# A change to a kernel

A Trainium2 kernel in raw Bass. Each change is traced through the code before it is run; then its result is given, and at the end why.

## The inputs

From the reference program:

~~~python
kernel_name = 'mk_adj_preln_d4_adj_r2_af1c97'
~~~

The reference program's inputs, by name, type and shape:

~~~text
x: float32 [1354, 256]
adj: float32 [1354, 1354]
L0_gnn_weight: float32 [256, 256]
L0_gnn_learnable_diag_1: float32 [256]
L0_gnn_bias: float32 [256]
L1_gnn_W_sa: float32 [256, 256]
L1_gnn_a_sa: float32 [1, 512]
L1_gnn_W_gcnb: float32 [256, 256]
L1_gnn_b_gcnb: float32 [256]
L1_gnn_Wa: float32 [1, 512]
L1_gnn_ba: float32 [1]
L1_gnn_Wb: float32 [1, 512]
L1_gnn_bb: float32 [1]
L2_gnn_W_stack: float32 [2, 256, 512]
L3_gnn_W1: float32 [256, 64]
L3_gnn_W2: float32 [64, 64]
L3_gnn_W3: float32 [256, 64]
L3_gnn_U1: float32 [2, 256, 256]
L3_gnn_U2: float32 [2, 256, 256]
L3_gnn_U3: float32 [2, 256, 256]
L3_gnn_gamma: float32 [256]
L3_gnn_beta: float32 [256]
~~~

## The kernel

This version passes the check below. Parts that the changes do not touch are left out, as marked.

~~~python
from contextlib import ExitStack
import concourse.bass as bass
from concourse import mybir
F32 = mybir.dt.float32
F32R = mybir.dt.float32r
U32 = mybir.dt.uint32
ALU = mybir.AluOpType
ACT = mybir.ActivationFunctionType
AX = mybir.AxisListType
P = 128
N = 1354
NT = -(-N // P)
NP = NT * P
# ... lines 14 to 18 left out
SLOPE = 0.01
P_NUC = 0.9
RT = 4
# ... lines 22 to 25 left out
COARSE_BITS = {"A0": 5, "A1": 8}
ACT_TILES = 4
DVE_TILES = NT - ACT_TILES
PJ = {name: NT * k for k, name in enumerate(["L0", "L1", "L2a", "L2b", "L3s", "L3q", "L3a"])}
GA = {name: NT * k for k, name in enumerate(["L0", "L1b", "L1a", "L2a", "L2b", "L3s", "L3t", "A0", "A1"])}
SCO = {name: NT * k for k, name in enumerate(["L2a", "L2b", "A0", "A1"])}
MSK = {name: NT * k for k, name in enumerate(["L1a", "L2a", "L2b"])}
KEEP = {name: NT * k for k, name in enumerate(["A0", "A1"])}
WPREP = {name: k + 1 for k, name in enumerate(["L0", "L1", "L1r", "L2a", "L2b", "L3s", "L3u", "L3q", "L3a"])}
NORM = {name: k + 1 for k, name in enumerate(["L0", "L1", "L2", "L3", "end"])}
def wait(eng, sem, value):
    if isinstance(value, int) and value <= 0:
        return
    eng.wait_ge(sem, value)
def pipeline(eng, *steps, peel=3, first=0, ring=2):
    def turn(t, place, static):
        for lag, step in steps:
            if static and not 0 <= t - lag < NT:
                continue
            step(t - lag, (place - lag) % ring)
    for t in range(first, peel):
        turn(t, t % ring, True)
    if peel < NT:
        assert (NT - peel) % ring == 0
        with eng.Fori(peel, NT - ring + 1, ring) as t:
            for k in range(ring):
# ... lines 52 to 57 stand in the diff
def build(nc, x, adjT, w0, d0, b0, w_sa, a_sa, w_gc, b_gc, wa, ba, wb, bb, w_l2, w1, w2, w3, u1, u2, u3, gamma,
          beta, out):
    with ExitStack() as ctx:
        def sb(name, shape, dt=F32, at=ctx):
            return at.enter_context(nc.sbuf_tensor(name, shape, dt))
        def sem(name):
            return ctx.enter_context(nc.semaphore(name))
# ... lines 65 to 67 left out
        FH = sb("feat_hi", [P, NT, D + 2], F32R)
# ... lines 69 to 71 left out
        TMP = sb("tmp", [P, NP])
# ... lines 73 to 79 left out
        stats = sb("stats", [P, NT, 6])
        mv = sb("mean_var", [P, NT, 2])
        var = sb("var_eps", [P, NT])
# ... lines 83 to 94 stand in the diff
        flag_i = sb("flag_int", [1, 3], U32)
        vab = sb("vab", [P, NT, 3])
        tab = sb("tab", [P, NT, 2])
        bab = sb("bab", [P, 2])
        d1 = sb("d1", [P, KB])
        hT_H = SH[:, 0, 0:KB * RT, :].rearrange("p (k r) i -> p k r i", k=KB)
        hT_L = SL[:, 0, 0:KB * RT, :].rearrange("p (k r) i -> p k r i", k=KB)
        rows_in = TMP[:, 0:RT * D].rearrange("p (r d) -> p r d", r=RT)
        raw = TMP[:, 0:KB * 520].rearrange("p (k n) -> p k n", k=KB)
        strip = TMP[:, :].rearrange("p (j i) -> p j i", j=NT)
        expt = [Y[:, :, :].rearrange("p t d -> p (t d)")[:, b * NP:(b + 1) * NP] for b in range(2)]
        l1_strip = [*expt, TMP[:, :]]
        with ExitStack() as scope:
            AT = sb("adj_t", [P, NT, NP], F32, scope)
            with ExitStack() as s1:
                F2H = sb("feat2_hi", [P, NT, D + 2], F32R, s1)
                F2L = sb("feat2_lo", [P, NT, D + 2], F32R, s1)
                SLB = sb("s_left", [P, NP], F32, s1)
# ... lines 113 to 119 left out
            with ExitStack() as s2:
                TH = sb("whs_t_hi", [P, 4, NP], F32R, s2)
                TL = sb("whs_t_lo", [P, 4, NP], F32R, s2)
# ... lines 123 to 131 left out
        with ExitStack() as scope:
            E = sb("e_rows", [P, NT, N], F32, scope)
            with ExitStack() as s4:
                TQH = sb("qk_t_hi", [P, 2, NP], F32R, s4)
# ... lines 136 to 142 stand in the diff
            VQL = sb("wqk_lo", [P, KB, D], F32R, scope)
            UA = sb("u_rows_a", [P, NT, D], F32, scope)
            ET2 = sb("kept_tile", [P, NP], F32, scope)
            gam = sb("gamma_bcast", [P, D], F32, scope)
            bet = sb("beta_bcast", [P, D], F32, scope)
# ... lines 148 to 150 left out
        OUT = [ctx.enter_context(nc.psum_tensor(f"out{b}", [P, BANK], F32)) for b in range(2)]
        pbank = [[SC[:, 0:BANK], SC[:, BANK:2 * BANK], SC[:, 2 * BANK:]],
                 [OUT[0][:, :], OUT[1][:, :], TP[:, 2 * BANK:]]]
        TPS = TP[:, 0:NP].rearrange("p (j i) -> p j i", j=NT)
# ... lines 155 to 161 stand in the diff
        var_ready, std_ready, norm_ready = sem("var_ready"), sem("std_ready"), sem("norm_ready")
        h_rows = sem("h_made")
        staged = sem("rows_staged")
        turned = sem("rows_turned")
        turn_hi, turn_lo = sem("turn_hi"), sem("turn_lo")
        projected = sem("projected")
        proj_hi, proj_read = sem("proj_hi"), sem("proj_read")
        strip_hi, strip_lo = sem("strip_hi"), sem("strip_lo")
        gathered, gather_read = sem("gathered"), sem("gather_read")
        q_staged, scored, maxed, exped = (sem(n) for n in ("q_staged", "scored", "maxed", "exped"))
        strip_turned, masked, kept = sem("strip_turned"), sem("masked"), sem("kept")
        z_summed, scored_z, e_raw = sem("z_summed"), sem("lrelu_made"), sem("e_raw")
# ... lines 174 to 180 stand in the diff
        second_look = {name: sem(f"second_look_{name}") for name in KEEP}
        raised = sem("raised")
        pads = sem("pads")
        col_sums = sem("col_sums")
        dve_done = sem("dve_done")
        fin, x_beta = sem("final_rows"), sem("x_plus_beta")
        dve_lead, dve_mid, dve_tail, dve_seq = (sem(n) for n in ("dve_lead", "dve_mid", "dve_tail", "dve_seq"))
        fin_a = sem("final_scaled")
# ... lines 189 to 191 left out
        def jrows(tile):
            return tile[:, 0:NP].rearrange("p (j i) -> p j i", j=NT)
        def turned_bank(b):
            return TP[:, BANK * b:BANK * b + D].rearrange("p (k i) -> p k i", k=KB)
        def turned_width(t, r):
            if r % 2:
                return t * P - P, 2 * P
            if isinstance(t, int) and t == NT - 1:
# ... lines 200 to 205 left out
        def cols(t):
            return bass.ds(t * P, P)
        @block.sync
        def _(sp):
# ... lines 210 to 219 left out
            sp.wait_ge(turned, PJ["L0"] + NT)
# ... lines 221 to 231 left out
            sp.wait_ge(strip_lo, GA["L2a"] + NT)
            sp.wait_ge(strip_hi, GA["L2a"] + NT)
            sp.dma_start(raw[:, :, 0:2 * D], w_rows(w_l2[1])).then_inc(ld_w, 16)
            sp.wait_ge(strip_lo, GA["L2b"] + NT)
            sp.wait_ge(strip_hi, GA["L2b"] + NT)
            sp.dma_start(raw[:, :, 0:D], w_rows(u1[0])).then_inc(ld_w, 16)
            sp.dma_start(raw[:, :, D:2 * D], w_rows(u2[0])).then_inc(ld_w, 16)
            sp.wait_ge(w_hi, WPREP["L3s"])
            sp.wait_ge(w_lo, WPREP["L3s"])
# ... lines 241 to 246 left out
            sp.wait_ge(strip_turned, SCO["A0"] + NT)
# ... lines 248 to 258 left out
        for name, count in (("L0", 1), ("L1", 6), ("L1r", 2), ("L2a", 1), ("L2b", 1), ("L3s", 2), ("L3u", 2),
# ... lines 260 to 263 left out
        def _(pool):
# ... lines 265 to 272 left out
            def lo_of_tmp(g0, src):
                def step(t, b):
                    wait(pool, strip_hi, g0 + t + 1)
                    wait(pool, gathered, g0 + t - 1)
                    pool.tensor_tensor(SL[:, b, :, :], jrows(src[t % 3 if len(src) == 3 else b]), SH[:, b, :, :].bitcast(F32),
                                       ALU.subtract).then_inc(strip_lo, 1)
                return step
            def stage_q(s0, kb, src_hi, src_lo, dst_hi, dst_lo):
                def step(t, b):
                    wait(pool, scored, s0 + t - 1)
                    pool.tensor_copy(dst_hi(b), src_hi[:, 0:kb, cols(t)])
                    pool.tensor_copy(dst_lo(b), src_lo[:, 0:kb, cols(t)]).then_inc(q_staged, 1)
                return step
            def q_l2(s0):
                return stage_q(s0, KB, TH, TL, lambda b: QH[:, b, :, :], lambda b: QL[:, b, :, :])
            def q_a(s0):
# ... lines 289 to 296 stand in the diff
                pool.tensor_tensor(
                    jrows(l1_strip[t % 3]), SLB[:, cols(t)].rearrange("p (a i) -> p a i", a=1).broadcast_to([P, NT, P]),
                    vab[:, :, 2:3].broadcast_to([P, NT, P]), ALU.add).then_inc(z_summed, 1)
            pool.wait_ge(proj_read, PJ["L1"] + NT)
            pool.wait_ge(proj_hi, PJ["L1"] + NT)
            pipeline(pool, (0, sum_z), (2, lo_of_tmp(GA["L1a"], l1_strip)), peel=NT)
            for name in ("L2a", "L2b"):
                pool.wait_ge(proj_read, PJ[name] + NT)
                pool.wait_ge(proj_hi, PJ[name] + NT)
                pipeline(pool, (0, q_l2(SCO[name])), (2, lo_of_tmp(GA[name], [TMP, TMP])))
            pool.wait_ge(masked, MSK["L2b"] + NT)
# ... lines 308 to 310 left out
            for name, pj in (("A0", "L3q"), ("A1", "L3a")):
                pool.wait_ge(proj_read, PJ[pj] + NT)
                pool.wait_ge(proj_hi, PJ[pj] + NT)
                pipeline(pool, (0, q_a(SCO[name])))
# ... lines 315 to 319 left out
        def _(act):
            def split_w(name, dst, src):
                act.wait_ge(raw_ready, WPREP[name])
# ... lines 323 to 327 left out
            def stage_norm(p0):
                def step(t, r):
                    wait(act, turned, p0 + t - 3)
                    act.activation(rows_in[:, r:r + 1, :], X[:, bass.ds(t, 1), :], ACT.Relu,
                                   bias=nmr[:, bass.ds(t, 1)], scale=rstd[:, bass.ds(t, 1)]).then_inc(staged, 1)
                return step
            def stage_copy(p0, src):
                def step(t, r):
                    wait(act, turned, p0 + t - 3)
                    act.activation(rows_in[:, r:r + 1, :], src[:, bass.ds(t, 1), :], ACT.Copy).then_inc(staged, 1)
                return step
            def turn(p0):
                def step(t, r):
                    wait(act, turned, p0 + t + 1)
                    wait(act, projected, p0 + t - 2 - r % 2)
                    act.activation(hT_H[:, :, r, :], turned_bank(r % 2), ACT.Copy).then_inc(turn_hi, 1)
                return step
            def evac(p0, *parts):
                def step(t, r):
                    wait(act, projected, p0 + t + 1)
                    ins = None
                    for part in parts:
                        done = part(t, r)
                        ins = ins if done is None else done
# ... lines 352 to 358 stand in the diff
                        ins = act.activation(dst(c, n)[:, which, :], src, ACT.Copy)
                    return ins if turned_products(t, r, banks) else None
                return part
            def copy_part(dst, bank, c0, n, scale=None):
                def part(t, r):
                    b = r % 2
                    if scale is None:
                        return act.activation(dst(t), pbank[b][bank][:, c0:c0 + n], ACT.Copy)
                    return act.activation(dst(t), pbank[b][bank][:, c0:c0 + n], ACT.Copy,
                                          scale=scale[:, bass.ds(t, 1)])
                return part
            def hi_of_adj(g0):
                def step(t, b):
                    wait(act, gathered, g0 + t - 1)
                    act.activation(SH[:, b, :, :], AT[:, :, cols(t)], ACT.Copy).then_inc(strip_hi, 1)
                return step
            def hi_of_tmp(g0, m0, src):
                def step(t, b):
                    wait(act, masked, m0 + t + 1)
                    wait(act, gathered, g0 + t - 1)
                    act.activation(SH[:, b, :, :], jrows(src[t % 3 if len(src) == 3 else b]), ACT.Copy).then_inc(strip_hi, 1)
                return step
            def exp_l2(s0):
                def step(t, b):
                    wait(act, maxed, s0 + t + 1)
                    wait(act, strip_turned, s0 + t - 1)
# ... lines 385 to 391 stand in the diff
            act.wait_ge(w_lo, WPREP["L0"])
            project_rows(PJ["L0"], stage_norm(PJ["L0"]), copy_part(lambda t: FH[:, bass.ds(t, 1), 0:D], 0, D, D))
            act.wait_ge(projected, PJ["L0"] + NT)
            act.wait_ge(ld_adj, 16 * NT)
            for t in range(2):
                hi_of_adj(GA["L0"])(t, t)
# ... lines 398 to 400 left out
            pipeline(act, (0, hi_of_adj(GA["L0"])), first=2)
            act.wait_ge(gathered, GA["L0"] + NT)
            root("L1")
            act.wait_ge(w_lo, WPREP["L1r"])
            project_rows(
                PJ["L1"], stage_norm(PJ["L1"]), copy_part(lambda t: FH[:, bass.ds(t, 1), 0:D + 2], 0, 0, D + 2),
                copy_part(lambda t: F2H[:, bass.ds(t, 1), 0:D], 1, 0, D),
# ... lines 408 to 420 stand in the diff
            root("L2")
            act.wait_ge(x_l1, 1)
            def norm_h(t, r=0):
                act.activation(H[:, bass.ds(t, 1), :], X[:, bass.ds(t, 1), :], ACT.Relu, bias=nmr[:, bass.ds(t, 1)],
                               scale=rstd[:, bass.ds(t, 1)]).then_inc(h_rows, 1)
            for name in ("L2a", "L2b"):
                if name == "L2b":
                    split_w("L2b", WH[:, :, 0:2 * D], raw[:, :, 0:2 * D])
                    act.wait_ge(gather_read, GA["L2a"] + NT)
                act.wait_ge(w_lo, WPREP[name])
                act.wait_ge(gathered, GA[name])
                project_rows(
                    PJ[name], stage_norm(PJ[name]) if name == "L2a" else stage_copy(PJ[name], H), copy_part(lambda t: FH[:, bass.ds(t, 1), 0:D], 0, 0, D),
                    turned_part(lambda c, n: TH[:, :, bass.ds(c, n)], 2),
                    before=[(1, norm_h)] if name == "L2a" else [])
                act.wait_ge(pads, 1)
                act.wait_ge(projected, PJ[name] + NT)
                pipeline(act, (0, exp_l2(SCO[name])), (1, hi_of_tmp(GA[name], MSK[name], [TMP, TMP])))
            act.wait_ge(gathered, GA["L2b"] + NT)
            act.wait_ge(adj_plus, 1)
            for t in range(2):
                hi_of_adj(GA["L3s"])(t, t)
            root("L3")
            each_tile(act, norm_h)
            pipeline(act, (0, hi_of_adj(GA["L3s"])), first=2)
            split_w("L3s", WH[:, :, 0:2 * D], raw[:, :, 0:2 * D])
            split_w("L3u", VH[:, :, :], raw[:, :, 0:2 * D])
            act.wait_ge(gather_read, GA["L3s"] + NT)
            act.wait_ge(gate_in, 2)
            act.wait_ge(w_lo, WPREP["L3u"])
            project_rows(
                PJ["L3s"], stage_copy(PJ["L3s"], UG), copy_part(lambda t: FH[:, bass.ds(t, 1), 0:D], 1, 0, D, rrow),
                copy_part(lambda t: G2H[:, bass.ds(t, 1), :], 1, D, D, rcol))
            act.wait_ge(projected, PJ["L3s"] + NT)
            pipeline(act, (0, hi_of_adj(GA["L3t"])))
            split_w("L3q", VQH[:, :, :], raw[:, :, 0:D])
            act.wait_ge(gather_read, GA["L3t"] + NT)
            act.wait_ge(w_lo, WPREP["L3q"])
            project_rows(
                PJ["L3q"], stage_copy(PJ["L3q"], H), lambda t, r: act.activation(FH[:, bass.ds(t, 1), 0:D], H[:, bass.ds(t, 1), :], ACT.Copy),
                turned_part(lambda c, n: TQH[:, :, bass.ds(c, n)], 1))
            def exp_a(s0):
                def step(t, b):
                    wait(act, maxed, s0 + t + 1)
                    act.activation(E[:, bass.ds(t, 1), :], [SC, TP][b][:, 0:N], ACT.Exp, bias=nmax[:, bass.ds(t, 1)],
                                   accum_out=zsum[:, bass.ds(t, 1)]).then_inc(exped, 1)
                return step
            def coarse(name):
                out2 = UA[:, :, :].rearrange("p t d -> p (t d)")
                before = COARSE_BITS["A0"] if name == "A1" else 0
                with act.Fori(0, COARSE_BITS[name], 1) as i:
                    act.wait_ge(cand_ready, i + (before + 1))
                    for k in range(2 * ACT_TILES):
                        t = DVE_TILES + k // 2
                        if k >= 2:
                            act.wait_ge(act_step, i * (2 * ACT_TILES) + (before * 2 * ACT_TILES + k - 1))
                        act.activation(out2[:, (k % 2) * N:(k % 2 + 1) * N], E[:, t, :],
                                       [ACT.Relu, ACT.Sign][k % 2], bias=nudged[:, t:t + 1],
                                       accum_out=[relu_sum, sign_sum][k % 2][:, t:t + 1]).then_inc(act_step, 1)
            def hi_of_turned(g0, s0):
                def step(t, b):
                    wait(act, strip_turned, s0 + t + 1)
                    wait(act, gathered, g0 + t - 1)
                    act.activation(SH[:, b, :, :], TPS, ACT.Copy).then_inc(strip_hi, 1)
# ... lines 485 to 491 left out
            act.wait_ge(w_lo, WPREP["L3a"])
# ... lines 493 to 502 left out
            def last(t):
                act.activation(Y[:, bass.ds(t, 1), :], Y[:, bass.ds(t, 1), :], ACT.Identity,
                               bias=nmr[:, bass.ds(t, 1)], scale=rstd[:, bass.ds(t, 1)]).then_inc(fin_a, 1)
            each_tile(act, last)
        @block.tensor
        def _(pe):
            def turn(p0):
                def step(t, r):
                    b = r % 2
                    wait(pe, staged, p0 + t + 1)
                    wait(pe, turn_hi, p0 + t - 1)
                    wait(pe, turn_lo, p0 + t - 1)
                    for k in range(KB):
                        ins = pe.transpose(TP[:, BANK * b + k * P:BANK * b + (k + 1) * P],
                                           rows_in[:, r, k * P:(k + 1) * P], ident[:, :])
                    ins.then_inc(turned, 1)
                return step
# ... lines 520 to 541 left out
            def project(p0, body):
                def step(t, r):
                    wait(pe, turn_lo, p0 + t + 1)
                    wait(pe, turn_hi, p0 + t + 1)
                    wait(pe, proj_read, p0 + t - 1)
                    wait(pe, proj_hi, p0 + t - 1)
                    body(t, r).then_inc(projected, 1)
# ... lines 549 to 551 left out
            def gather(g0, *groups):
                def step(t, b):
                    wait(pe, strip_hi, g0 + t + 1)
                    wait(pe, strip_lo, g0 + t + 1)
                    wait(pe, gather_read, g0 + t - 1)
                    for c0, fh, fl, n in groups:
                        for m, (left, right) in enumerate([(SH, fh), (SL, fh), (SH, fl)]):
                            for j in range(NT):
                                ins = pe.matmul(OUT[b][:, c0:c0 + n], left[:, b, j, :], right[:, j, 0:n],
                                                start=(m == 0 and j == 0), stop=(m == 2 and j == NT - 1))
                    ins.then_inc(gathered, 1)
                return step
            def scores_l2(s0):
                def step(t, b):
                    wait(pe, q_staged, s0 + t + 1)
                    wait(pe, exped, s0 + t)
                    for c, n in CHUNKS:
                        for m, (q, k2) in enumerate([(QH, TH), (QL, TH), (QH, TL)]):
                            for k in range(KB):
                                ins = pe.matmul(SC[:, c:c + n], q[:, b, k, :], k2[:, KB + k, c:c + n],
                                                start=(m == 0 and k == 0), stop=(m == 2 and k == KB - 1))
                    ins.then_inc(scored, 1)
                return step
            def turn_l2(s0, m0):
                def step(t, b):
                    wait(pe, exped, s0 + t + 1)
                    wait(pe, masked, m0 + t)
                    for j in range(NT):
                        ins = pe.transpose(TP[:, j * P:(j + 1) * P], expt[b][:, j * P:(j + 1) * P], ident[:, :])
                    ins.then_inc(strip_turned, 1)
                return step
            def scores_a(s0):
                def step(t, b):
                    wait(pe, q_staged, s0 + t + 1)
                    wait(pe, exped, s0 + t - 1)
                    for c, n in CHUNKS:
                        for m, (q, k2) in enumerate([(AQH, TQH), (AQL, TQH), (AQH, TQL)]):
                            ins = pe.matmul([SC, TP][b][:, c:c + n], q[:, b, :], k2[:, 1, c:c + n], start=(m == 0),
                                            stop=(m == 2))
                    ins.then_inc(scored, 1)
                return step
            def turn_a(s0, k0, g0):
                def step(t, b):
                    wait(pe, kept, k0 + t + 1)
                    wait(pe, strip_hi, g0 + t)
                    wait(pe, strip_lo, g0 + t)
                    for j in range(NT):
                        ins = pe.transpose(TP[:, j * P:(j + 1) * P], kept_t[b][:, j * P:(j + 1) * P], ident[:, :])
                    ins.then_inc(strip_turned, 1)
                return step
            one = (0, FH, FL, D)
            pe.wait_ge(consts, 4)
            pe.wait_ge(w_lo, WPREP["L0"])
            project_rows(PJ["L0"], lambda t, r: rows_times(r, pbank[r % 2][0], WH, WL, 0, 2 * D))
            pe.wait_ge(proj_read, PJ["L0"] + NT)
            pe.wait_ge(proj_hi, PJ["L0"] + NT)
            pipeline(pe, (0, gather(GA["L0"], one)))
            pe.wait_ge(w_lo, WPREP["L1r"])
            pe.wait_ge(gather_read, GA["L0"] + NT)
            def proj_l1(t, r):
                bank = pbank[r % 2]
                rows_times(r, bank[0][:, 0:D + 6], WH, WL, 0, D + 6)
                rows_times(r, bank[1][:, 0:D], WH, WL, D + 6, D)
                return rows_times_turned(r, r + 1, bank[2][:, 0:P], WrH, WrL, 0)
# ... lines 616 to 622 stand in the diff
            ins.then_inc(w12_t, 1)
            pe.wait_ge(w12_c, 1)
            for k in range(KB):
# ... lines 626 to 628 left out
            pipeline(pe, (0, gather(GA["L1b"], (0, FH, FL, D + 2))))
            pipeline(pe, (0, gather(GA["L1a"], (0, F2H, F2L, D + 2))))
# ... lines 631 to 633 left out
                return ins if both is None else both
            for name in ("L2a", "L2b"):
                pe.wait_ge(w_lo, WPREP[name])
# ... lines 637 to 643 stand in the diff
                pipeline(pe, (0, scores_l2(SCO[name])), (1, turn_l2(SCO[name], MSK[name])), (2, gather(GA[name], one)))
            pe.wait_ge(adj_plus, 2)
            pipeline(pe, (0, gather(GA["L3s"], (0, FH, FL, D + 2))))
            pe.wait_ge(w_lo, WPREP["L3u"])
            pe.wait_ge(gather_read, GA["L3s"] + NT)
# ... lines 649 to 651 left out
            project_rows(PJ["L3s"], proj_l3s)
            pe.wait_ge(proj_read, PJ["L3s"] + NT)
            pe.wait_ge(proj_hi, PJ["L3s"] + NT)
            pipeline(pe, (0, gather(GA["L3t"], one, (D, G2H, G2L, D))))
            pe.wait_ge(w_lo, WPREP["L3q"])
# ... lines 657 to 665 left out
            for name, pj in (("A0", "L3q"), ("A1", "L3a")):
                pe.wait_ge(proj_read, PJ[pj] + NT)
                pe.wait_ge(proj_hi, PJ[pj] + NT)
                pipeline(pe, (0, scores_a(SCO[name])))
# ... lines 670 to 673 left out
                pipeline(pe, (0, turn_a(SCO[name], KEEP[name], GA[name])), (1, gather(GA[name], one)))
                if name == "A0":
                    pe.wait_ge(w_lo, WPREP["L3a"])
# ... lines 677 to 679 left out
        def _(dve):
# ... lines 681 to 693 left out
            def stat(t, src):
                return dve.bn_stats(stats[:, bass.ds(t, 1), :], src[:, bass.ds(t, 1), :])
# ... lines 696 to 708 left out
            def split_w(name, dst, src, hi):
                dve.wait_ge(w_hi, WPREP[name])
                dve.tensor_tensor(dst, src, hi.bitcast(F32), ALU.subtract).then_inc(w_lo, 1)
            def turn(p0):
                def step(t, r):
                    wait(dve, turn_hi, p0 + t + 1)
                    wait(dve, projected, p0 + t - 2 - r % 2)
                    dve.tensor_tensor(hT_L[:, :, r, :], turned_bank(r % 2), hT_H[:, :, r, :].bitcast(F32),
                                      ALU.subtract).then_inc(turn_lo, 1)
                return step
# ... lines 719 to 724 left out
            def evac(p0, body):
                def step(t, r):
                    wait(dve, projected, p0 + t + 1)
                    wait(dve, proj_hi, p0 + t + 1)
                    body(t, r).then_inc(proj_read, 1)
                return step
            def project_rows(p0, body, peel=7):
                pipeline(dve, (2, turn(p0)), (4, evac(p0, body)), peel=peel, ring=RT)
            def lo_of_turned(t, r, dst_lo, dst_hi, banks):
                ins = None
                for c, n, src, which in turned_products(t, r, banks):
                    ins = lo(dst_lo[:, which, bass.ds(c, n)], src, dst_hi[:, which, bass.ds(c, n)])
# ... lines 737 to 739 left out
            def lo_of_adj(g0):
                def step(t, b):
                    wait(dve, strip_hi, g0 + t + 1)
                    wait(dve, gathered, g0 + t - 1)
                    lo(SL[:, b, :, :], AT[:, :, cols(t)], SH[:, b, :, :]).then_inc(strip_lo, 1)
                return step
            def read(g0, body):
                def step(t, b):
                    wait(dve, gathered, g0 + t + 1)
                    body(t, b).then_inc(gather_read, 1)
                return step
            one = lambda a, t: a[:, bass.ds(t, 1)]
            row = lambda a, t, n=D: a[:, bass.ds(t, 1), 0:n]
            dve.wait_ge(ld_small, 16 * 2)
            then(dve.tensor_scalar(d1[:, :], d1[:, :], 1.0, None, ALU.add))
            dve.wait_ge(ld_w, LD["L0"])
            for k in range(KB):
                ins = dve.tensor_scalar(raw[:, k, D:2 * D], raw[:, k, 0:D], d1[:, k:k + 1], None, ALU.mult)
            ins.then_inc(raw_ready, 1)
            split_w("L0", WL[:, :, 0:2 * D], raw[:, :, 0:2 * D], WH[:, :, 0:2 * D])
            dve.wait_ge(ld_x, 16)
            norm_stats("L0", X)
            link0 = chain(dve_tail, 1)
            def evac_l0(t, r):
                b = r % 2
                lo(row(FL, t), pbank[b][0][:, D:2 * D], row(FH, t))
                link0(t, 1, dve.tensor_tensor(row(X, t), row(X, t), pbank[b][0][:, 0:D], ALU.add))
                return dve.tensor_tensor(row(X, t), row(X, t), bcast[:, :], ALU.add)
            project_rows(PJ["L0"], evac_l0)
            dve.wait_ge(proj_read, PJ["L0"] + NT)
            dve.wait_ge(ld_adj, 16 * NT)
            for t in range(2):
                lo_of_adj(GA["L0"])(t, t)
            dve.wait_ge(ld_w, LD["L1"])
            dve.wait_ge(ld_l1, 16 * 4)
            for k in range(KB):
                for side in range(2):
                    then(dve.tensor_tensor_reduce(out=junk[:, :], in0=raw[:, k, D + 6:D + 6 + D],
                                                  in1=abc[:, side * D:(side + 1) * D], scale=1.0, scalar=0.0,
                                                  op0=ALU.mult, op1=ALU.add, accum_out=wlr[:, k, side:side + 1]))
            dve.tensor_copy(raw[:, :, D + 4:D + 5], wlr[:, :, 1:2])
            dve.memset(raw[:, :, D + 5:D + 6], 0.0).then_inc(raw_ready, 2)
            split_w("L1", WL[:, :, 0:D + 6 + D], raw[:, :, 0:D + 6 + D], WH[:, :, 0:D + 6 + D])
            split_w("L1r", WrL[:, :, :], wlr[:, :, 0:1].broadcast_to([P, KB, P]), WrH[:, :, :])
            dve.tensor_scalar(F2L[:, :, D:D + 2], onezero[:, :, :], 0.0, None, ALU.mult)
            link_x0 = chain(dve_mid, 1)
            def read_l0(t, b):
                link_x0(t, 1, dve.tensor_tensor(row(X, t), row(X, t), OUT[b][:, 0:D], ALU.subtract))
# ... lines 788 to 797 stand in the diff
            then(dve.tensor_scalar(colsum, colsum, 1.0, 1e-12, ALU.add, ALU.max))
            then(dve.reciprocal(rcol, colsum))
            def evac_l1(t, r):
                b = r % 2
                lo(row(FL, t, D + 2), pbank[b][0][:, 0:D + 2], row(FH, t, D + 2))
                lo(row(F2L, t), pbank[b][1][:, 0:D], row(F2H, t))
                return dve.tensor_copy(vab[:, bass.ds(t, 1), :], pbank[b][0][:, D + 2:D + 5])
            project_rows(PJ["L1"], evac_l1)
            dve.wait_ge(w12_t, 1)
# ... lines 807 to 816 stand in the diff
                ins = dve.tensor_scalar(tab[:, :, c:c + 1], tab[:, :, c:c + 1], bab[:, c:c + 1], None, ALU.add)
            ins.then_inc(gate_in, 1)
            dve.wait_ge(ld_w, LD["L2a"])
            mark(raw_ready)
            split_w("L2a", WL[:, :, 0:2 * D], raw[:, :, 0:2 * D], WH[:, :, 0:2 * D])
# ... lines 822 to 832 stand in the diff
                dve.scalar_tensor_tensor(out=e, in0=AT[:, :, cols(t)], scalar=0.0, in1=e, op0=ALU.not_equal,
                                         op1=ALU.mult).then_inc(masked, 1)
            def read_l1a(t, b):
                link_t(t, 1, dve.tensor_scalar(one(den, t), OUT[b][:, D:D + 1], 1e-5, None, ALU.add))
                link_t(t, 2, dve.reciprocal(one(rden, t), one(den, t)))
                link_t(t, 3, dve.tensor_tensor(one(ra, t), one(rden, t), tab[:, bass.ds(t, 1), 0], ALU.mult))
                link_t(t, 4, dve.tensor_scalar(row(U1B, t), row(U1B, t), tab[:, bass.ds(t, 1), 1], None, ALU.mult))
                return dve.scalar_tensor_tensor(out=row(U1B, t), in0=OUT[b][:, 0:D], scalar=one(ra, t), in1=row(U1B, t),
# ... lines 841 to 844 left out
                then(dve.tensor_tensor(X[:, t0:t1, :], X[:, t0:t1, :], U1B[:, t0:t1, :], ALU.add))
                for t in range(t0, t1):
                    stat(t, X)
# ... lines 848 to 854 stand in the diff
            dve.wait_ge(dve_done, 1)
            norm_stats("L2")
            for b in range(2):
                ins = dve.memset(expt[b][:, N:NP], 0.0)
            ins.then_inc(pads, 1)
            mark(x_l1)
            for name in ("L2a", "L2b"):
                last = name == "L2b"
                if last:
                    dve.wait_ge(gather_read, GA["L2a"] + NT)
                    dve.wait_ge(ld_w, LD["L2b"])
                    mark(raw_ready)
                    split_w("L2b", WL[:, :, 0:2 * D], raw[:, :, 0:2 * D], WH[:, :, 0:2 * D])
                def evac_l2(t, r):
                    ins = lo(row(FL, t), pbank[r % 2][0][:, 0:D], row(FH, t))
# ... lines 870 to 872 left out
                def top(t, b):
                    wait(dve, scored, SCO[name] + t + 1)
                    dve.tensor_reduce(one(nmax, t), SC[:, 0:N], AX.X, ALU.max, negate=True).then_inc(maxed, 1)
                def mask(t, b):
                    wait(dve, strip_turned, SCO[name] + t + 1)
                    wait(dve, strip_hi, GA[name] + t)
                    wait(dve, strip_lo, GA[name] + t)
                    dve.tensor_tensor(strip, TPS, AT[:, :, cols(t)], ALU.mult).then_inc(masked, 1)
                link2 = chain(dve_tail, 4 if last else 2)
                def read_l2(t, b):
                    wait(dve, exped, SCO[name] + t + 1)
# ... lines 884 to 886 left out
                    ins = dve.scalar_tensor_tensor(out=row(H, t), in0=vrow[:, :], scalar=SLOPE, in1=vrow[:, :],
# ... lines 888 to 892 left out
                    return ins
                pipeline(dve, (0, top), (1, mask), (2, read(GA[name], read_l2)))
            dve.wait_ge(gather_read, GA["L2b"] + NT)
# ... lines 896 to 901 stand in the diff
                then(lo(FL[:, t0:t1, 0:D], H[:, t0:t1, :], FH[:, t0:t1, 0:D]))
            mark(adj_plus)
            dve.wait_ge(ld_w, LD["L3s"])
            mark(raw_ready)
# ... lines 906 to 912 stand in the diff
            split_w("L3s", WL[:, :, 0:2 * D], raw[:, :, 0:2 * D], WH[:, :, 0:2 * D])
            dve.wait_ge(ld_w, LD["L3u"])
            dve.wait_ge(gate_in, 2)
            mark(raw_ready)
            split_w("L3u", VL[:, :, :], raw[:, :, 0:2 * D], VH[:, :, :])
            link_s = chain(dve_tail, 1)
            def evac_l3s(t, r):
                b = r % 2
                dve.scalar_tensor_tensor(out=row(FL, t), in0=pbank[b][1][:, 0:D], scalar=one(rrow, t),
                                         in1=row(FH, t).bitcast(F32), op0=ALU.mult, op1=ALU.subtract)
# ... lines 923 to 928 left out
            project_rows(PJ["L3s"], evac_l3s)
            dve.wait_ge(proj_read, PJ["L3s"] + NT)
# ... lines 931 to 936 left out
            pipeline(dve, (0, lo_of_adj(GA["L3t"])), (1, read(GA["L3t"], read_l3t)))
# ... lines 938 to 941 left out
            dve.memset(raw[:, :, 192:256], 0.0).then_inc(raw_ready, 1)
            split_w("L3q", VQL[:, :, :], raw[:, :, 0:D], VQH[:, :, :])
            def evac_l3q(t, r):
                lo_of_turned(t, r, TQL, TQH, 1)
                return lo(row(FL, t), row(H, t), row(FH, t))
            project_rows(PJ["L3q"], evac_l3q)
            dve.wait_ge(consts, 5)
            for name in ("A0", "A1"):
                def top_a(t, b):
                    wait(dve, scored, SCO[name] + t + 1)
                    dve.tensor_reduce(one(nmax, t), [SC, TP][b][:, 0:N], AX.X, ALU.max, negate=True).then_inc(maxed, 1)
                pipeline(dve, (0, top_a))
                dve.wait_ge(exped, SCO[name] + NT)
                n = int(name == "A1")
                dve.tensor_scalar(target, zsum, P_NUC, None, ALU.mult)
                for kt in kept_t:
                    ins = dve.memset(kt[:, N:NP], 0.0)
                then(ins)
                def search(s, turns, base, own):
# ... lines 961 to 964 left out
                    with dve.Fori(0, turns, 1) as i:
# ... lines 966 to 974 left out
                        if own < NT:
                            dve.tensor_scalar(nudged, cand, -(1.0 - 2.0 ** -20), None,
                                              ALU.mult).then_inc(cand_ready, 1)
                        first = done[0]
# ... lines 979 to 986 left out
                        if own < NT:
                            dve.wait_ge(act_step, i * (2 * ACT_TILES) + ((n * COARSE_BITS["A0"] + 1) * 2 * ACT_TILES))
# ... lines 989 to 1132 left out
                def raise_taken(t, b):
                    wait(dve, strip_turned, SCO[name] + t - 1)
# ... lines 1135 to 1141 left out
                def lo_turned(t, b):
                    wait(dve, strip_hi, GA[name] + t + 1)
                    wait(dve, gathered, GA[name] + t - 1)
                    lo(SL[:, b, :, :], TPS, SH[:, b, :, :]).then_inc(strip_lo, 1)
# ... lines 1146 to 1155 left out
                pipeline(dve, (0, raise_taken), (1, keep_e), (2, lo_turned), (3, read(GA[name], read_a)),
                         peel=NT)
# ... lines 1158 to 1201 left out
~~~

## The check

Each version is built for the chip and then run in the instruction-level simulator with its race detector on. The run must end, and the outputs must be finite and agree with the reference within bounds. A version can fail by a data race, a semaphore race, a deadlock, NaN or inf, wrong values, a read of memory that it has not written, or a refusal by the build. The simulator fills memory that was never written with NaN and refuses most reads of bytes that still belong to an earlier tile. The race detector takes semaphore waits and drains, with what follows from them, as order. Queue order serves between TensorE's matmuls and transposes, except in the row-tile case below; on another engine it does not order a compute instruction's write after an earlier compute instruction's read, whatever the distance. It also counts as data races, when nothing orders them, two engines on one PSUM bank and 32-partition quadrant, reads included; two matmuls from different row tiles of one tiling mode into one bank and quadrant; and two Pool instructions in which different Q7 cores both read or both write the same 16 partitions, the cores being counted from each operand's start partition. A wait on an engine's compute instruction covers its earlier compute instructions. Most reads of SBUF or PSUM bytes last written under another tensor's name are refused, padding included.

## Change 1, to the kernel above

~~~diff
--- before.py
+++ after.py
@@ -52,6 +52,11 @@
                 turn(t + k, (peel + k) % ring, False)
     for t in range(NT, NT + max(lag for lag, _ in steps)):
         turn(t, t % ring, True)
+def later(step, first):
+    def rest(t, place):
+        if not isinstance(t, int) or t >= first:
+            step(t, place)
+    return rest
 def each_tile(eng, step):
     with eng.Fori(0, NT, 1) as t:
         step(t)
@@ -83,12 +88,12 @@
         std = sb("std", [P, NT])
         rstd = sb("rstd", [P, NT])
         nmr = sb("neg_mean_rstd", [P, NT])
-        small = sb("small", [P, 36, NT])
+        small = sb("small", [P, 33, NT])
         nmax, zsum, rz, rowsum, rrow, colsum, rcol = (small[:, k, :] for k in range(7))
         cut, mass, bits, cand, keep, zkept, rkept, target = (small[:, 7 + k, :] for k in range(8))
-        den, rden, ra, rowsc, colsc = (small[:, 15 + k, :] for k in range(5))
+        den, rden, ra = (small[:, 15 + k, :] for k in range(3))
         nudged, relu_sum, sign_sum, upper, below, above, strict, ties, qlim, short, over, acc, open_, tied, bad = (
-            small[:, 20 + k, :] for k in range(15))
+            small[:, 18 + k, :] for k in range(15))
         top8 = sb("top8", [P, 3, NT, 8])
         flags = sb("flags", [P, 3])
         real = sb("real_row", [P, 1])
@@ -136,7 +141,7 @@
                 TQL = sb("qk_t_lo", [P, 2, NP], F32R, s4)
             with ExitStack() as s5:
                 EQ = sb("is_tie", [P, NT, N], mybir.dt.uint8, s5)
-            hold = sb("qk_hold", [P, 4 * NP], F32, scope)
+            sb("qk_hold", [P, 4 * NP], F32, scope)
             AQH = sb("aq_hi", [P, 2, P], F32R, scope)
             AQL = sb("aq_lo", [P, 2, P], F32R, scope)
             VQH = sb("wqk_hi", [P, KB, D], F32R, scope)
@@ -155,7 +160,6 @@
         ld_x, ld_adj, ld_small, ld_l1, ld_w, ld_late, stored = (sem(n) for n in (
             "ld_x", "ld_adj", "ld_small", "ld_l1", "ld_w", "ld_late", "stored"))
         consts = sem("consts")
-        d_made = sem("d_made")
         raw_ready = sem("raw_ready")
         w_hi, w_lo = sem("w_hi"), sem("w_lo")
         w12_t, w12_c, w12_m, w12_d = (sem(n) for n in ("w12_t", "w12_c", "w12_m", "w12_d"))
@@ -174,7 +178,7 @@
         gate_in, gate_out = sem("gate_in"), sem("gate_out")
         sig_out, x_l1 = sem("sig_out"), sem("x_l1")
         adj_plus = sem("adj_plus")
-        cand_ready, act_mass, act_step = sem("cand_ready"), sem("act_mass"), sem("act_step")
+        cand_ready, act_step = sem("cand_ready"), sem("act_step")
         flag_ready, flag_sum = sem("flag_ready"), sem("flag_sum")
         general = {name: sem(f"general_{name}") for name in KEEP}
         tie_step = {name: sem(f"tie_step_{name}") for name in KEEP}
@@ -289,8 +293,9 @@
                 return stage_q(s0, 1, TQH, TQL, lambda b: AQH[:, b:b + 1, :], lambda b: AQL[:, b:b + 1, :])
             pool.wait_ge(projected, PJ["L1"] + NT)
             def sum_z(t, b):
-                wait(pool, strip_hi, GA["L1a"] + t - 2)
-                wait(pool, strip_lo, GA["L1a"] + t - 2)
+                if t >= 3:
+                    pool.wait_ge(strip_hi, GA["L1a"] + t - 2)
+                    pool.wait_ge(strip_lo, GA["L1a"] + t - 2)
                 if t == 2:
                     pool.wait_ge(w_hi, WPREP["L2a"])
                     pool.wait_ge(w_lo, WPREP["L2a"])
@@ -352,7 +357,7 @@
                     ins.then_inc(proj_hi, 1)
                 return step
             def project_rows(p0, stage, *parts, peel=7, before=()):
-                pipeline(act, *before, (0, stage), (2, turn(p0)), (4, evac(p0, *parts)), peel=peel, ring=RT)
+                pipeline(act, (2, turn(p0)), (0, stage), *before, (4, evac(p0, *parts)), peel=peel, ring=RT)
             def turned_part(dst, banks):
                 def part(t, r):
                     for c, n, src, which in turned_products(t, r, banks):
@@ -385,7 +390,6 @@
                     act.activation(expt[b][:, 0:N], SC[:, 0:N], ACT.Exp, bias=nmax[:, bass.ds(t, 1)],
                                    accum_out=zsum[:, bass.ds(t, 1)]).then_inc(exped, 1)
                 return step
-            fh = lambda n: (lambda t: FH[:, t, 0:n] if isinstance(t, int) else FH[:, bass.ds(t, 1), 0:n])
             split_w("L0", WH[:, :, 0:2 * D], raw[:, :, 0:2 * D])
             act.wait_ge(ld_x, 16)
             root("L0")
@@ -408,13 +412,15 @@
                 copy_part(lambda t: SLB[:, cols(t)], 2, 0, P))
             act.wait_ge(projected, PJ["L1"] + NT)
             pipeline(act, (0, hi_of_adj(GA["L1b"])))
+            def exp_l1(t, b):
+                wait(act, scored_z, t + 1)
+                act.activation(l1_strip[t % 3], l1_strip[t % 3], ACT.Exp, scale=-1.0).then_inc(e_raw, 1)
+            for t in range(2):
+                exp_l1(t, t)
             split_w("L2a", WH[:, :, 0:2 * D], raw[:, :, 0:2 * D])
             act.wait_ge(gate_in, 1)
             act.activation(tab[:, :, :], tab[:, :, :], ACT.Sigmoid).then_inc(gate_out, 1)
-            def exp_l1(t, b):
-                wait(act, scored_z, t + 1)
-                act.activation(l1_strip[t % 3], l1_strip[t % 3], ACT.Exp, scale=-1.0).then_inc(e_raw, 1)
-            pipeline(act, (0, exp_l1), (1, hi_of_tmp(GA["L1a"], MSK["L1a"], l1_strip)), peel=NT)
+            pipeline(act, (0, later(exp_l1, 2)), (1, hi_of_tmp(GA["L1a"], MSK["L1a"], l1_strip)), peel=NT)
             for t0, t1 in PIECES:
                 act.wait_ge(gather_read, GA["L1a"] + t1)
                 act.activation(U1B[:, t0:t1, :], U1B[:, t0:t1, :], ACT.Sigmoid).then_inc(sig_out, 1)
@@ -616,7 +622,7 @@
             project_rows(PJ["L1"], proj_l1)
             pe.wait_ge(proj_read, PJ["L1"] + NT)
             pe.wait_ge(proj_hi, PJ["L1"] + NT)
-            pe.wait_ge(raw_ready, WPREP["L1r"] + 0)
+            pe.wait_ge(raw_ready, WPREP["L1r"])
             pe.wait_ge(ld_w, LD["L1r"])
             for k in range(KB):
                 ins = pe.transpose(TP[0:64, k * P:(k + 1) * P], raw[:, k, 0:64], ident[:, :])
@@ -637,7 +643,8 @@
                 pe.wait_ge(w12_d, 1)
                 pe.wait_ge(gather_read, GA[name])
                 pe.wait_ge(masked, MSK[name])
-                pe.wait_ge(exped, SCO[name]) if name != "L2a" else None
+                if name != "L2a":
+                    pe.wait_ge(exped, SCO[name])
                 project_rows(PJ[name], proj_l2)
                 pe.wait_ge(proj_read, PJ[name] + NT)
                 pe.wait_ge(proj_hi, PJ[name] + NT)
@@ -788,10 +795,7 @@
                 return stat(t, X)
             def sum_column(t, b):
                 dve.tensor_reduce(one(colsum, t), AT[:, bass.ds(t, 1), :], AX.X, ALU.add).then_inc(col_sums, 1)
-            def lo_after_two(t, b):
-                if not isinstance(t, int) or t >= 2:
-                    lo_of_adj(GA["L0"])(t, b)
-            pipeline(dve, (0, lo_after_two), (1, read(GA["L0"], read_l0)), (0, sum_column))
+            pipeline(dve, (0, later(lo_of_adj(GA["L0"]), 2)), (1, read(GA["L0"], read_l0)), (0, sum_column))
             dve.wait_ge(gather_read, GA["L0"] + NT)
             norm_stats("L1")
             dve.wait_ge(col_sums, NT)
@@ -807,10 +811,19 @@
             dve.tensor_copy(raw[0:64, 1, 128:128 + D], TP[0:64, 0:D]).then_inc(w12_c, 1)
             dve.wait_ge(w12_m, 1)
             dve.tensor_copy(W12[:, :, :], TP[:, BANK:BANK + 128].rearrange("p (k n) -> p k n", k=KB)).then_inc(w12_d, 1)
+            def z_l1(t, b):
+                wait(dve, z_summed, t + 1)
+                z = l1_strip[t % 3]
+                dve.scalar_tensor_tensor(out=z, in0=z, scalar=SLOPE, in1=z, op0=ALU.mult,
+                                         op1=ALU.max).then_inc(scored_z, 1)
+            def z_early(t, b):
+                if isinstance(t, int) and t in (1, NT - 1):
+                    k = (1, NT - 1).index(t)
+                    z_l1(k, k)
             def read_l1b(t, b):
                 dve.tensor_copy(tab[:, bass.ds(t, 1), :], OUT[b][:, D:D + 2])
                 return dve.tensor_tensor(row(U1B, t), OUT[b][:, 0:D], bgc[:, :], ALU.add)
-            pipeline(dve, (0, lo_of_adj(GA["L1b"])), (1, read(GA["L1b"], read_l1b)))
+            pipeline(dve, (0, lo_of_adj(GA["L1b"])), (1, read(GA["L1b"], read_l1b)), (1, z_early))
             dve.wait_ge(gather_read, GA["L1b"] + NT)
             then(dve.tensor_tensor(tab[:, :, :], tab[:, :, :], vab[:, :, 0:2], ALU.add))
             for c in range(2):
@@ -822,11 +835,6 @@
             dve.wait_ge(w_lo, WPREP["L2a"])
             dve.wait_ge(gate_out, 1)
             link_t = chain(dve_tail, 4)
-            def z_l1(t, b):
-                wait(dve, z_summed, t + 1)
-                z = l1_strip[t % 3]
-                dve.scalar_tensor_tensor(out=z, in0=z, scalar=SLOPE, in1=z, op0=ALU.mult,
-                                         op1=ALU.max).then_inc(scored_z, 1)
             def mask_l1(t, b):
                 wait(dve, e_raw, t + 1)
                 e = jrows(l1_strip[t % 3])
@@ -848,7 +856,7 @@
             def add_early(t, b):
                 if t >= NT - 2:
                     add_piece(t - (NT - 2))
-            pipeline(dve, (1, mask_l1), (0, z_l1), (3, read(GA["L1a"], read_l1a)),
+            pipeline(dve, (1, mask_l1), (0, later(z_l1, 2)), (3, read(GA["L1a"], read_l1a)),
                      (3, add_early), peel=NT)
             add_piece(2)
             mark(dve_done)
@@ -896,6 +904,8 @@
             norm_stats("L3")
             dve.tensor_copy(FH[:, :, D:D + 2], onezero[:, :, :])
             dve.tensor_scalar(FL[:, :, D:D + 2], onezero[:, :, :], 0.0, None, ALU.mult)
+            for t in range(2):
+                lo_of_adj(GA["L3s"])(t, t)
             for t0, t1 in PIECES:
                 dve.wait_ge(h_rows, NT + t1)
                 then(dve.tensor_copy(FH[:, t0:t1, 0:D], H[:, t0:t1, :]))
@@ -906,7 +916,7 @@
             def read_l3s(t, b):
                 dve.tensor_copy(one(rowsum, t), OUT[b][:, D:D + 1])
                 return dve.tensor_copy(row(UG, t), OUT[b][:, 0:D])
-            pipeline(dve, (0, lo_of_adj(GA["L3s"])), (1, read(GA["L3s"], read_l3s)))
+            pipeline(dve, (0, later(lo_of_adj(GA["L3s"]), 2)), (1, read(GA["L3s"], read_l3s)))
             dve.wait_ge(gather_read, GA["L3s"] + NT)
             then(dve.tensor_scalar(rowsum, rowsum, 1e-12, None, ALU.max))
             dve.reciprocal(rrow, rowsum).then_inc(gate_in, 1)
~~~

### Trace

1. Hunks in order.
 - `later(step, first)` is added: it skips integer t below `first`.
 - `small` goes from 36 to 33 slots; `rowsc` and `colsc` go, and 15 names move to 18+k.
 - The name `hold` is dropped, its allocation kept. Semaphores `d_made` and `act_mass` go, and so does lambda `fh`.
 - Pool `sum_z`: the waits on `strip_hi`/`strip_lo` apply only from t=3. It writes `l1_strip` (two halves of Y, then TMP).
 - ACT `project_rows`: order becomes turn, stage, before, evac.
 - ACT: `exp_l1(0)` and `(1)` move ahead of `split_w("L2a")`; the pipeline uses `later(exp_l1, 2)`.
 - PE: `+ 0` removed, and a conditional expression becomes an `if`.
 - DVE: `lo_after_two` becomes `later(...)`. `z_l1` moves up, with `z_early` at lag 1 of the L1b pipeline, and later `later(z_l1, 2)`.
 - DVE: `lo_of_adj(GA["L3s"])` for t=0,1 moves before the FH/FL fill.

2. Constants: NT = 11, NP = 1408. Y's view gives two NP strips from NT*D, so D = 256. GA: L1b = 11, L1a = 22, L2a = 33, L2b = 44, L3s = 55.

3. `small`: 0–6, 7–14, 15–17 and 18–32 are 7+8+3+15 = 33 slots, disjoint and within shape. Printed lines use none of `rowsc`, `colsc`, `hold`, `d_made`, `act_mass` or `fh`. Left-out lines could name them; that is not visible. The footprint shrinks by 132 bytes, and fp32 element alignment holds.

4. Pool `sum_z(0)` formerly waited for strips 20. What did that protect? It writes Y and reads SLB and `vab[:, :, 2:3]`. SLB comes from ACT evac, `vab` from `evac_l1`; `proj_hi` and `proj_read` at PJ["L1"]+11 precede the pipeline. Apart from the strips' own `sum_z`, `z_l1` and `exp_l1`, no printed instruction between there and L1a touches Y: `read_l1b` writes `tab` and U1B, the w12 block writes raw and W12, and the strips are cut from AT. U1B must be separate, since `read_l1a` uses it while the strips live. Where the left-out lines place the other tensors is unseen. Within the print nothing else touches those bytes.

5. `sum_z(2)` writes TMP, which holds `raw`. It waits `w_hi` and `w_lo` for L2a, so both splits have read raw. PE's raw transposes precede the DVE wait on `w12_t`, which precedes that split. `sum_z(3)` rewrites strip 0 after `strip_hi` ≥ 23 (ACT's read) and `strip_lo` ≥ 23 (Pool's own read). `sum_z(10)` waits for 30: L1a tile 7, the last user of slot 1. The reuse distance stays three.

6. Can Pool's first `strip_lo` increment mix with DVE's 22 from L1b? `lo_of_tmp(0)` runs after `sum_z(2)`, whose `w_lo` wait is on a DVE split issued after the whole L1b pipeline. A wait on a compute instruction covers its engine's earlier compute instructions, so count 22 is complete before Pool adds 23. `strip_hi` comes from ACT alone. The removed waits leave no semaphore race.

7. DVE `z_early`: L1b has peel=3, ring=2. Turn 1 calls it with 0: nothing. Turn 2 calls it with 1: k=0, `z_l1(0,0)` waits `z_summed` ≥ 1. Turns 3–10 run in the Fori with symbolic t, so the body is skipped. Tail turn 11 gives 10: k=1, `z_l1(1,1)` waits ≥ 2. Each runs exactly once, on Y and not TMP. Pool's sums 0 and 1 need only the L1 projection, which is over, so DVE does not wait on its own later work.

8. ACT and DVE around L1a. ACT finishes `hi_of_adj(L1b)`, then `exp_l1(0)` and `(1)` wait `scored_z` 1 and 2. DVE's turn 11 supplies the second without waiting on ACT beyond strips already made. `split_w("L2a")` waits for `raw_ready`, marked afterwards by DVE; its refill is in left-out SP lines. DVE then waits `w_lo`, raised by its own split once ACT has raised `w_hi`, and `gate_out`: ACT reaches `w_hi` and `gate_out`.
 Turn 1: DVE `mask_l1(0)` has `e_raw` ≥ 1, and ACT `hi_of_tmp(0)` has masked ≥ 1. Turn 2: `mask_l1(1)` uses `e_raw` 2, then `z_l1(2)` waits `z_summed` 3, given once Pool sees L2a weights. Turn 3: ACT `exp_l1(3)` needs `z_l1(3)`, needing `sum_z(3)`, needing strips at 23: ACT turn 1 and Pool turn 2. Turn 10: ACT `exp_l1(10)` needs `sum_z(10)`, needing 30, made by ACT at turn 8 and Pool at turn 9. No cycle. Single-engine increments of `scored_z` and `e_raw` reach 11.

9. ACT `project_rows` order. At turn T, `turn(T-2)` now precedes `stage(T)`. It waits `turned` T-1, which needs rows up to T-2 staged: done at ACT turn T-2. PE's `turn(T-2)` needs `turn_hi` and `turn_lo` T-3: done.
 It also waits `projected` T-4 (even T) or T-5 (odd). With PE project lag L (left out), project(T-5) sits behind PE turn(T-5+L) at worst, needing staged T-4+L; T are staged, so L ≤ 4 suffices. The unmoved evac(T-4) needs project(T-4) behind PE turn(T-4+L), with T+1 staged: also L ≤ 4. The new order asks nothing stricter. T=2: `turn(0)` waits turned 1, row 0 staged. T=12: `turn(10)` waits turned 11, all staged.

10. Buffers under that order: `stage(T)` rewrites `rows_in` slot T%4 after turned T-3, covering row T-4, as its own wait states. `hT_H` keeps its `projected` wait. `norm_h(T-1)` writes H from X and still precedes evac(T-4), so `proj_hi` covers it; L2's H users come after evac. `stage_norm` reads X, not H. A `turn_hi` wait now covers one fewer H row, but no printed reader of H hangs on it.

11. Early L3s lows. `lo_of_adj(0)` waits `strip_hi` ≥ 56 and gathered ≥ 54. Slot 0 was last read by L2b tile 10, needing gathered 55: is that ordered? DVE's preceding `wait_ge(gather_read, GA["L2b"] + NT)` and its own last read wait give 55. Tile 1 waits 55 itself.
 AT must already be changed for `adj_plus`: ACT waits `adj_plus` ≥ 1 before its two highs, and DVE's mark comes later, after `h_rows`, so the 1 comes from elsewhere (left-out lines after Pool's `masked` wait). DVE reads AT behind `strip_hi`, inheriting that order. ACT issues both highs before `root("L3")`, so they need nothing from this point of DVE.

12. `strip_lo` owner changes from Pool (through 55) to DVE (56): gathered 55 required PE to see `strip_lo` 55, so the increments are ordered. SP's `strip_lo` wait at 55 is met by Pool's increment to 55 alone. PE still waits `adj_plus` 2 before gathering, so FH/FL are complete. `later(lo_of_adj, 2)` makes tile 2 at turn 2 and 3–10 symbolically: total 11. The L0 replacement has the same predicate.

13. Operands: no new operand kind appears; `z_l1` is unchanged SBUF work in place. PE's `if` matches the old expression.

14. Weighing. The riskiest new access is Pool's early write of Y strips 0 and 1; the L1 `proj_read`/`proj_hi` waits close its inputs, and apart from the strips' own `z_l1` and `exp_l1` nothing printed touches Y there. The early SL write is closed by the `gather_read` wait at L2b+NT. Residual risk lies in left-out aliases or uses of removed names. The forecast is a pass.

Verdict before the run: it passes the check (chance of passing: 88 in 100).

### Result

The version passed the check.

## Why change 1 passed

A near version deadlocked:

~~~text
DeadlockException: Deadlock detected!
simulate(): machine quiescent with 6 timeline(s) still parked — deadlock:
  Core 0: PL waits for ACT, ACT waits for PE, PE waits for PL.
  The program has branches, so an instruction said to be still to come may never run.
  Core 0: PL is stuck at I-125 (EventSemaphore, just before kernel.py:302): strip_hi (Sem127) is 16 and must be >= 20. ACT I-686 (Activation, kernel.py:378) adds 1 on each pass of its loop, and ACT is stuck in that loop at I-9357; 42 more instructions would add to it.
[cut]
~~~

From that version to this one (the hunks that bear on the fault; 7 others are left out):

~~~diff
--- before.py
+++ after.py
@@ -295,6 +294,7 @@
             pool.wait_ge(projected, PJ["L1"] + NT)
             def sum_z(t, b):
-                wait(pool, strip_hi, GA["L1a"] + t - 2)
-                wait(pool, strip_lo, GA["L1a"] + t - 2)
+                if t >= 3:
+                    pool.wait_ge(strip_hi, GA["L1a"] + t - 2)
+                    pool.wait_ge(strip_lo, GA["L1a"] + t - 2)
                 if t == 2:
                     pool.wait_ge(w_hi, WPREP["L2a"])
~~~

The easiest place to break was `z_early`, which puts DVE's `wait(dve, z_summed, t + 1)` inside the L1b pipeline. `if t >= 3:` in `sum_z` keeps it safe: Pool's sums 0 and 1 wait for no strip and need only the finished L1 projection.

The near version kept `wait(pool, strip_hi, GA["L1a"] + t - 2)`, which is 20 at t=0, nine L1b strips. DVE reaches `z_l1(0, 0)` at turn 2 with `strip_lo` at 14. PE can gather tiles 0 to 2, so `gathered` is 14. ACT's tile 4 needs 14 and runs; its tile 5 needs 15. `strip_hi` therefore stops at 11 + 5 = 16, the message's "is 16 and must be >= 20". Pool waits for ACT, ACT for PE, PE likely for DVE's next `strip_lo`, and DVE for Pool's `z_summed`. The printed part names PL as PE's partner, likely because Pool also increments `strip_lo`; DVE's wait is not in it.

In the earlier passing kernel `z_l1` ran only after the L1b pipeline, so the wait for 20 was met. From t=3 the waits still guard strip reuse (`t % 3`). The rule is from code and message: a wait must not need work queued behind another wait that it feeds.

On a chip. No chip run of this version is shown, and a pass in the simulator leaves that open.

The trace in hindsight. Step 7 decided it: "Pool's sums 0 and 1 need only the L1 projection, which is over, so DVE does not wait on its own later work". Step 4 asked what the old wait for 20 protected and looked only at memory; it did not see that keeping it would close a cycle with `z_early`. Recounted, 33 slots, 132 bytes, waits 23 and 30, turns 2 and 11, and 55 and 56 all hold. Steps 3, 4, 8, 9, 10 and 11 leaned on left-out lines (removed names, aliases of Y, the SP refill, PE's lag, readers of H, the first `adj_plus`); the pass settles these doubts for the simulator only.

To carry over. When a consumer's first steps move into an earlier pipeline, recompute the producer's first waits with numbers: a wait harmless after that pipeline can demand strips which the consumer itself now holds up.
